# A change to a kernel

A Trainium2 kernel in raw Bass. Each change is traced through the code before it is run; then its result is given, and at the end why.

## The kernel

This version passes the check below. Parts that the changes do not touch are left out, as marked.

~~~python
from contextlib import ExitStack
import concourse.bass as bass
from concourse import mybir
ALU = mybir.AluOpType
ACT = mybir.ActivationFunctionType
AX = mybir.AxisListType
F32 = mybir.dt.float32
F32R = mybir.dt.float32r
BF16 = mybir.dt.bfloat16
I32 = mybir.dt.int32
P = 128
T = 512
# ... lines 13 to 15 left out
BETA_EPS = 1e-6
MASKED = -1e30
def raw(ap):
    return ap.bitcast(F32)
def two_block_kernel(nc, x_in, W_in, conv_w, conv_b, W_g, b_g, forget_base, W_out,
# ... lines 21 to 23 left out
    N, _, D = x_in.shape
    HR = W_out.shape[1]
    C2 = HR // 2
    TAPS = conv_w.shape[2]
    E0, _, I0 = w1.shape
    E1, I1, _ = W1.shape
    R = A1.shape[1]
    NQ, _, DH = Wq.shape
    K0, K1 = 4, 2
    NB = N * J
    SCALE = float(D) ** -0.5
    assert D == P and I0 == 2 * P and I1 == 2 * P and T == x_in.shape[1]
    root = ExitStack()
    scope = [root]
    def sb(name, shape, dt=F32):
        return scope[-1].enter_context(nc.sbuf_tensor(name, shape, dt))
    def ps(name, shape, dt=F32):
        return scope[-1].enter_context(nc.psum_tensor(name, shape, dt))
    def sem(name):
# ... lines 43 to 48 stand in the diff
        return nc.tensor.matmul(dst, w_lo, m_hi, start=False, stop=stop)
    with root:
        xres = sb("xres", [P, NB, D])
        x_hi = sb("x_hi", [P, N * T], F32R)
        x_lo = sb("x_lo", [P, N * T], F32R)
        yT = sb("yT", [P, N * T])
        gT = sb("gT", [P, N * T], F32R)
        ident = sb("ident", [P, P])
        sel = sb("sel", [P, E0, P], F32R)
        s_const0 = sem("const_zeroed")
# ... lines 59 to 62 left out
        with scope[-1], nc.Block() as block:
            @block.sync
            def _(sp):
                for n in range(N):
                    sp.dma_start(xres[:, n * J:(n + 1) * J, :],
                                 x_in[n].rearrange("(j p) d -> p j d", p=P)).then_inc(s_xload, 16)
                sp.wait_ge(s_xload, 16 * N)
# ... lines 70 to 84 left out
        def norm_and_route(tag, E, K, router_load, router_transposed, bias_load):
            scope.append(ExitStack())
            with scope[-1]:
# ... lines 88 to 90 left out
                xn = sb(tag + "xn", [P, 2, J, D])
# ... lines 92 to 121 left out
                s_hi = sem(tag + "x_hi_ready")
# ... lines 123 to 129 left out
                with nc.Block() as block:
# ... lines 131 to 141 left out
                    def _(dve):
# ... lines 143 to 148 left out
                        nc.vector.tensor_scalar(rstd[:], mv[:, :, 1], LN_EPS, None, ALU.add).then_inc(s_var, 1)
# ... lines 150 to 159 left out
                        nc.vector.tensor_tensor(rw_lo[:, 0:E], rw[:, 0:E], raw(rw_hi[:, 0:E]),
                                                ALU.subtract).then_inc(s_rwh, 1)
# ... lines 162 to 164 left out
                        for n in range(N):
                            if n >= 2:
                                dve.wait_ge(s_tr, n - 1)
                            for j in range(J):
                                k = n * J + j
                                nc.vector.tensor_scalar(xn[:, n % 2, j, :], xres[:, k, :], mv[:, k, 0:1],
                                                        rstd[:, k:k + 1], ALU.subtract,
                                                        ALU.mult).then_inc(s_xn, 1)
                            if n >= 1:
                                dve.wait_ge(s_hi, n)
                                nc.vector.tensor_tensor(x_lo[:, (n - 1) * T:n * T], p_x[:, (n - 1) % 2, :],
                                                        raw(x_hi[:, (n - 1) * T:n * T]),
                                                        ALU.subtract).then_inc(s_lo, 1)
                        dve.wait_ge(s_hi, N)
                        nc.vector.tensor_tensor(x_lo[:, (N - 1) * T:N * T], p_x[:, (N - 1) % 2, :],
                                                raw(x_hi[:, (N - 1) * T:N * T]), ALU.subtract).then_inc(s_lo, 1)
# ... lines 181 to 188 left out
                        if bias_load is not None:
                            dve.wait_ge(s_rb, 16)
                            chain(nc.vector.tensor_tensor(lg[:, :, 0:E], p_lg[:, :, 0:E],
                                                          rb[:, 0:E].unsqueeze(1).broadcast_to([P, NB, E]), ALU.add))
# ... lines 193 to 195 left out
                        chain(nc.vector.tensor_tensor(lg[:, :, 0:E], lg[:, :, 0:E], over_experts(mx[:]), ALU.subtract))
                        dve.wait_ge(s_exp, 1)
                        chain(nc.vector.tensor_reduce(out=sm[:], in_=pr[:, :, 0:E], op=ALU.add, axis=AX.X))
                        chain(nc.vector.reciprocal(sm[:], sm[:]))
                        chain(nc.vector.tensor_tensor(pr[:, :, 0:E], pr[:, :, 0:E], over_experts(sm[:]), ALU.mult))
# ... lines 201 to 212 left out
                        chain(nc.vector.tensor_tensor(pr[:, :, 0:E], pr[:, :, 0:E], cut[:, :, 0:E], ALU.mult))
                        chain(nc.vector.tensor_reduce(out=sm[:], in_=pr[:, :, 0:E], op=ALU.add, axis=AX.X))
                        chain(nc.vector.reciprocal(sm[:], sm[:]))
                        chain(nc.vector.tensor_tensor(pr[:, :, 0:E], pr[:, :, 0:E], over_experts(sm[:]), ALU.mult))
                        chain(nc.vector.memset(c2[:], 0.0))
                        chain(nc.vector.tensor_copy(c_hi[:, :, 0:E], pr[:, :, 0:E]))
                        chain(nc.vector.tensor_copy(c2[:, :, 0:E], raw(c_hi[:, :, 0:E])))
                        nc.vector.tensor_tensor(c2[:, :, 16:16 + E], pr[:, :, 0:E], raw(c_hi[:, :, 0:E]),
                                                ALU.subtract).then_inc(s_c2, 1)
                    @block.scalar
                    def _(act):
                        act.wait_ge(s_var, 1)
                        nc.scalar.activation(rstd[:], rstd[:], ACT.Sqrt).then_inc(s_std, 1)
                        for n in range(N):
                            act.wait_ge(s_tr, n + 1)
                            nc.scalar.activation(x_hi[:, n * T:(n + 1) * T], p_x[:, n % 2, :],
                                                 ACT.Copy).then_inc(s_hi, 1)
                        act.wait_ge(s_rt, 3)
                        nc.scalar.activation(pr[:, :, 0:E], lg[:, :, 0:E], ACT.Exp).then_inc(s_exp, 1)
                        for n in range(N):
                            act.wait_ge(s_gt, n + 1)
                            nc.scalar.activation(gT[:, n * T:(n + 1) * T], p_g[:, n % 2, :],
                                                 ACT.Copy).then_inc(s_gc, 1)
                    @block.tensor
                    def _(pe):
# ... lines 238 to 240 left out
                        for n in range(N):
# ... lines 242 to 249 left out
                        for k in range(NB):
                            if k % J == 0:
                                pe.wait_ge(s_lo, k // J + 1)
                            last = mm3(p_lg[:, k, 0:E], x_hi[:, k * P:(k + 1) * P], x_lo[:, k * P:(k + 1) * P],
# ... lines 254 to 256 left out
                        for n in range(N):
# ... lines 258 to 263 left out
            scope.pop()
        norm_and_route("a_", E0, K0, router_w, False,
                       router_b.rearrange("(a e) -> a e", a=1).broadcast_to([P, E0]))
        scope.append(ExitStack())
        with scope[-1]:
            win_raw = sb("win_raw", [C2, 4, D])
            wg_raw = sb("wg_raw", [C2, 4, HR])
            wout_raw = sb("wout_raw", [D, HR])
            win_hi = sb("win_hi", [D, 4, C2], F32R)
# ... lines 273 to 280 stand in the diff
            fb = sb("fb", [C2, 2])
# ... lines 282 to 301 stand in the diff
            p_i = ps("p_i", [P, 2, T])
            s_ld = sem("r_weights_loaded")
            s_wt = sem("r_weights_transposed")
            s_wh = sem("r_weights_high")
            s_wl = sem("r_weights_low")
            s_small = sem("r_small_step")
            s_sp = sem("r_softplus_step")
            pad = TAPS - 1
            with nc.Block() as block:
                @block.sync
                def _(sp):
# ... lines 313 to 316 left out
                    with nc.allow_non_contiguous_dma(reason="a few hundred bias values"):
                        sp.dma_start(cb[:], conv_b.rearrange("(c p) -> p c", p=C2)).then_inc(s_ld, 16)
                        sp.dma_start(bg[:], b_g.rearrange("(c p) -> p c", p=C2)).then_inc(s_ld, 16)
# ... lines 320 to 322 left out
                def _(pe):
                    pe.wait_ge(s_ld, 7 * 16)
                    for c in range(4):
                        last = nc.tensor.transpose(p_gate[:, 0, c * C2:(c + 1) * C2], win_raw[:, c, :],
                                                   ident[0:C2, 0:C2])
                    last.then_inc(s_wt, 1)
                    for hc in range(2):
                        for gc in range(4):
                            last = nc.tensor.transpose(p_f[0:C2, hc, gc * C2:(gc + 1) * C2],
                                                       wg_raw[:, gc, hc * C2:(hc + 1) * C2], ident[0:C2, 0:C2])
                    last.then_inc(s_wt, 1)
                    for hc in range(2):
                        last = nc.tensor.transpose(p_i[0:C2, 0, hc * P:(hc + 1) * P],
                                                   wout_raw[:, hc * C2:(hc + 1) * C2], ident[:])
                    last.then_inc(s_wt, 1)
                splits = [
                    (lambda: win_hi[:].rearrange("p a b -> p (a b)"), lambda: win_lo[:].rearrange("p a b -> p (a b)"),
                     lambda: p_gate[:, 0, 0:4 * C2], 1),
                    (lambda: wg_hi[:, 0:4, :].rearrange("p a b -> p (a b)"), lambda: wg_lo[:, 0:4, :].rearrange("p a b -> p (a b)"),
# ... lines 342 to 349 stand in the diff
                    for hi, lo, src, need in splits:
                        act.wait_ge(s_wt, need)
                        nc.scalar.activation(hi(), src(), ACT.Copy).then_inc(s_wh, 1)
                    act.wait_ge(s_ld, 7 * 16)
                    nc.scalar.activation(spt[:], fb[:], ACT.Abs).then_inc(s_sp, 1)
                    act.wait_ge(s_sp, 1)
                    nc.scalar.activation(spt[:], spt[:], ACT.Exp, scale=-1.0).then_inc(s_sp, 1)
                    act.wait_ge(s_sp, 2)
                    nc.scalar.activation(spt[:], spt[:], ACT.Ln, bias=1.0).then_inc(s_sp, 1)
                @block.vector
                def _(dve):
                    for k, (hi, lo, src, need) in enumerate(splits):
                        dve.wait_ge(s_wh, k + 1)
# ... lines 363 to 369 stand in the diff
                    dve.wait_ge(s_small, 1)
# ... lines 371 to 377 stand in the diff
            s_xl = sem("r_conv_low")
            s_fi = sem("r_gates_projected")
            s_tf = sem("r_forget_tanh")
            s_ti = sem("r_input_tanh")
            s_al = sem("r_alpha")
            s_a2 = sem("r_alpha_squared")
            s_be = sem("r_beta")
            s_gl = sem("r_gelu")
# ... lines 386 to 489 stand in the diff
            s_l = sem(tag + "weights_low")
            return s_h, s_l
# ... lines 492 to 503 stand in the diff
                p_gate = ps(tag + "p_gate", [P, 2, T])
                p_acc = ps(tag + "p_acc", [P, T])
                p_tr = ps(tag + "p_tr", [P, T])
                B = 1 if gated else 2
                s_up = sem(tag + "up_done")
                s_h = sem(tag + "activated")
                s_lin = sem(tag + "linear_gated")
                s_g = sem(tag + "gated")
                s_hi = sem(tag + "gated_high")
                s_lo = sem(tag + "gated_low")
                s_dn = sem(tag + "down_done")
                s_ys = sem(tag + "tile_sum")
                s_tr = sem(tag + "tile_transposed")
                s_xr = sem(tag + "residual_added")
                s_out = sem(tag + "stored")
                def blocks(run):
                    run(0, first=True, last=False)
                    yield 1, N - 1
                    run(N - 1, first=False, last=True)
# ... lines 523 to 529 stand in the diff
                            pe.wait_ge(s_g, q + 1)
                            nc.tensor.matmul(p_gate[:, e % 2, :], sel[:, e, :], gT[:, tile_cols(n)],
                                             start=True, stop=True)
                            pe.wait_ge(s_h, q + 1)
                            for c in range(2):
                                last = mm3(p_up[:, e % B, c, :], up_hi[:, e, c, :], up_lo[:, e, c, :], x_h, x_l)
                            last.then_inc(s_up, 1)
                            if gated:
                                pe.wait_ge(s_g, q + 2)
                                for c in range(2):
                                    last = mm3(p_lin[:, 0, c, :], lin_hi[:, e, c, :], lin_lo[:, e, c, :], x_h, x_l)
                                last.then_inc(s_lin, 1)
                        def down(n, e):
                            pe.wait_ge(s_lo, n * E + e + 3)
                            if e == 0:
                                pe.wait_ge(s_ys, n + 1)
                                for k, b in enumerate((b2_hi, b2_lo)):
# ... lines 547 to 554 stand in the diff
                            pe.wait_ge(s_xr, n + 1)
                            for j in range(J):
                                last = nc.tensor.transpose(p_tr[:, j * P:(j + 1) * P], ys[:, j * P:(j + 1) * P],
                                                           ident[:])
# ... lines 559 to 574 stand in the diff
                        with pe.Fori(1, N - 1) as n:
                            tile(n, False, False)
                        tile(N - 1, False, True)
                    @block.scalar
                    def _(act):
                        act.sem_inc(s_h, B)
                        def activate(n, e):
                            q = n * E + e
                            act.wait_ge(s_up, q + 1)
                            act.wait_ge(s_g, q + 1)
                            for c in range(2):
                                last = nc.scalar.activation(h[:, e % 2, c, :], p_up[:, e % B, c, :], act_fn,
                                                            bias=bias_up[:, e, c:c + 1])
                            last.then_inc(s_h, 1)
                        def high(n, e):
# ... lines 590 to 596 stand in the diff
                            for k in range(1, E + 1):
                                if k < E:
                                    activate(n, k)
                                elif not last:
                                    activate(n + 1, 0)
                                high(n, k - 1)
                        tile(0, True, False)
                        with act.Fori(1, N - 1) as n:
                            tile(n, False, False)
                        tile(N - 1, False, True)
                    @block.vector
                    def _(dve):
                        dve.sem_inc(s_g, 2)
                        dve.sem_inc(s_lo, 2)
                        dve.sem_inc(s_ys, 1)
                        dve.sem_inc(s_xr, 1)
                        def gate(n, e):
                            q = n * E + e
                            dve.wait_ge(s_h, q + B + 1)
                            dve.wait_ge(s_lo, q + 1)
                            if not gated:
                                nc.vector.tensor_tensor(g[:, e % 2, :, :], h[:, e % 2, :, :],
                                                        p_gate[:, e % 2, :].unsqueeze(1).broadcast_to([P, 2, T]),
                                                        ALU.mult).then_inc(s_g, 1)
                            else:
                                nc.vector.tensor_tensor(h[:, e % 2, :, :], h[:, e % 2, :, :],
                                                        p_gate[:, e % 2, :].unsqueeze(1).broadcast_to([P, 2, T]),
                                                        ALU.mult).then_inc(s_hg, 1)
                                dve.wait_ge(s_hg, q + 1)
                                dve.wait_ge(s_lin, q + 1)
                                for c in range(2):
                                    last = nc.vector.scalar_tensor_tensor(
                                        out=g[:, e % 2, c, :], in0=p_lin[:, 0, c, :], scalar=bias_lin[:, e, c:c + 1],
                                        in1=h[:, e % 2, c, :], op0=ALU.add, op1=ALU.mult)
                                last.then_inc(s_g, 1)
                        def low(n, e):
# ... lines 633 to 642 stand in the diff
                            dve.wait_ge(s_tr, n + 1)
                            rows = xres[:, bass.ds(n * J, J), :]
                            nc.vector.tensor_tensor(rows, p_tr[:].rearrange("p (j d) -> p j d", j=J), rows,
                                                    ALU.add).then_inc(s_xr, 1)
                        def tile(n, first, last):
                            if first:
                                gate(n, 0)
                            for k in range(1, E + 1):
                                if k < E:
                                    gate(n, k)
# ... lines 653 to 659 stand in the diff
                            if last:
                                tile_sum(n)
                                residual(n)
                        s_hg = s_halfgated
                        tile(0, True, False)
                        with dve.Fori(1, N - 1) as n:
                            tile(n, False, False)
                        tile(N - 1, False, True)
                    if store:
                        @block.sync
                        def _(sp):
                            with sp.Fori(0, N) as n:
                                sp.wait_ge(s_xr, n + 2)
                                sp.dma_start(out[bass.ds(n, 1)].rearrange("a (j p) d -> p (a j) d", p=P),
                                             xres[:, bass.ds(n * J, J), :]).then_inc(s_out, 16)
                            sp.wait_ge(s_out, 16 * N)
            scope.pop()
        s_halfgated = sem("half_gated")
        def split_parts(parts, s_hi, s_lo, block, before=0, s_before=None):
            @block.scalar
            def _(act):
                if s_before is not None:
                    act.wait_ge(s_before, before)
                for hi, lo, src in parts:
                    nc.scalar.activation(hi, src, ACT.Copy).then_inc(s_hi, 1)
            @block.vector
            def _(dve):
                for k, (hi, lo, src) in enumerate(parts):
                    dve.wait_ge(s_hi, k + 1)
                    nc.vector.tensor_tensor(lo, src, raw(hi), ALU.subtract).then_inc(s_lo, 1)
        scope.append(ExitStack())
        with scope[-1]:
# ... lines 692 to 696 left out
            b2_hi = sb("b2_hi", [P, D], F32R)
            b2_lo = sb("b2_lo", [P, D], F32R)
            scope.append(ExitStack())
            with scope[-1]:
# ... lines 701 to 703 left out
                b2_raw = sb("b2_raw", [P, D])
# ... lines 705 to 710 left out
                with nc.Block() as block:
# ... lines 712 to 728 left out
                    def _(act):
                        act.wait_ge(s_ew, 5 * 16)
                        for hi, lo, src in parts:
                            nc.scalar.activation(hi, src, ACT.Copy).then_inc(s_ewh, 1)
                    @block.vector
                    def _(dve):
                        nc.vector.memset(b2_raw[:], 0.0).then_inc(s_b2z, 1)
                        for k, (hi, lo, src) in enumerate(parts):
                            dve.wait_ge(s_ewh, k + 1)
                            nc.vector.tensor_tensor(lo, src, raw(hi), ALU.subtract).then_inc(s_ewl, 1)
# ... lines 739 to 741 left out
            experts("e0_", E0, w1_hi, w1_lo, b1T, None, None, None, w2_hi, w2_lo, b2_hi, b2_lo, ACT.Gelu, False)
# ... lines 743 to 745 left out
        with scope[-1]:
            wq_raw = sb("wq_raw", [D, NQ, DH])
            wk_raw = sb("wk_raw", [D, DH])
            wv_raw = sb("wv_raw", [D, DH])
            wp_raw = sb("wp_raw", [NQ * DH, D])
            bp_col = sb("bp_col", [D, 1])
            wq_rep = sb("wq_rep", [D, NQ // 2, 2, 4, DH])
            wk_rep = sb("wk_rep", [D, 8, DH])
            wv_rep = sb("wv_rep", [D, 8, DH])
            wq_hi = sb("wq_hi", [D, NQ // 2, P], F32R)
            wq_lo = sb("wq_lo", [D, NQ // 2, P], F32R)
            wk_hi = sb("wk_hi", [D, P], F32R)
            wk_lo = sb("wk_lo", [D, P], F32R)
            wv_hi = sb("wv_hi", [D, P], F32R)
            wv_lo = sb("wv_lo", [D, P], F32R)
            wp_hi = sb("wp_hi", [D, P], F32R)
            wp_lo = sb("wp_lo", [D, P], F32R)
# ... lines 763 to 806 left out
            with nc.Block() as block:
                @block.sync
                def _(sp):
# ... lines 810 to 813 left out
                    with nc.allow_non_contiguous_dma(reason="128 bias values"):
# ... lines 815 to 838 left out
                def _(dve):
                    dve.wait_ge(s_al_, 5 * 16)
                    nc.vector.tensor_copy(wq_rep[:].rearrange("p a b c d -> p (a b) c d"),
                                          wq_raw[:].unsqueeze(2).broadcast_to([D, NQ, 4, DH])).then_inc(s_rep, 1)
                    nc.vector.tensor_copy(wk_rep[:], wk_raw[:].unsqueeze(1).broadcast_to([D, 8, DH])).then_inc(s_rep, 1)
                    nc.vector.tensor_copy(wv_rep[:], wv_raw[:].unsqueeze(1).broadcast_to([D, 8, DH])).then_inc(s_rep, 1)
# ... lines 845 to 850 left out
                    nc.vector.tensor_scalar(q_m[:], bit[:, 0:1], -1.0, None, ALU.mult).then_inc(s_bits, 1)
                    nc.vector.tensor_scalar(k_m[:], bit[:, 1:2], -1.0, None, ALU.mult).then_inc(s_bits, 1)
                    nc.vector.memset(raw(kz[:]), 0.0)
# ... lines 854 to 859 left out
                    for k, (hi, lo, src) in enumerate(wparts):
                        dve.wait_ge(s_th, k + 1)
                        nc.vector.tensor_tensor(lo, src, raw(hi), ALU.subtract).then_inc(s_tl, 1)
                @block.scalar
                def _(act):
                    act.wait_ge(s_rep, 3)
                    act.wait_ge(s_al_, 5 * 16)
                    for hi, lo, src in wparts:
                        nc.scalar.activation(hi, src, ACT.Copy).then_inc(s_th, 1)
# ... lines 869 to 888 left out
            with nc.Block() as block:
                @block.tensor
                def _(pe):
                    with pe.Fori(0, N) as n:
# ... lines 893 to 897 left out
                        for w_hi_, w_lo_ in [(wk_hi[:], wk_lo[:])] + \
                                [(wq_hi[:, g, :], wq_lo[:, g, :]) for g in range(NQ // 2)] + [(wv_hi[:], wv_lo[:])]:
                            claim()
                            mm3(p_a[:], w_hi_, w_lo_, x_h, x_l).then_inc(s_pa, 1)
# ... lines 902 to 948 left out
                        mm3(p_a[:], wp_hi[:], wp_lo[:], at_hi[:], at_lo[:]).then_inc(s_yo, 1)
                @block.scalar
                def _(act):
                    act.sem_inc(s_ex, 1)
                    with act.Fori(0, N) as n:
                        act.wait_ge(s_pa, n * (NQ // 2 + 3) + 1)
                        nc.scalar.activation(ktmp[:], p_a[:], ACT.Copy).then_inc(s_pah, 1)
                        for g in range(NQ // 2):
                            act.wait_ge(s_pa, n * (NQ // 2 + 3) + 2 + g)
                            nc.scalar.activation(qtmp[:], p_a[:], ACT.Copy).then_inc(s_pah, 1)
                        for hd in range(NQ):
# ... lines 960 to 962 left out
                            nc.scalar.activation(ex[:, hd % 2, :], p_st[:, 0:1280], ACT.Exp,
                                                 scale=SCALE).then_inc(s_ex, 1)
                @block.vector
                def _(dve):
                    dve.sem_inc(s_pad, 1)
                    dve.sem_inc(s_mx, 1)
                    dve.sem_inc(s_at, 1)
                    with dve.Fori(0, N) as n:
                        dve.wait_ge(s_pah, n * (NQ // 2 + 1) + 1)
                        for half in range(2):
                            r = slice(64 * half, 64 * half + 64)
                            last = nc.vector.scalar_tensor_tensor(out=kz[r, half, :], in0=raw(ktmp[r, :]), scalar=k_m[r, :],
                                                                  in1=p_a[r, :], op0=ALU.mult, op1=ALU.add)
                        last.then_inc(s_pad, 1)
                        for g in range(NQ // 2):
                            dve.wait_ge(s_pah, n * (NQ // 2 + 1) + 2 + g)
                            nc.vector.scalar_tensor_tensor(out=qs[:, g, :], in0=raw(qtmp[:]), scalar=q_m[:],
                                                           in1=p_a[:], op0=ALU.mult, op1=ALU.add).then_inc(s_pad, 1)
# ... lines 981 to 1000 left out
                        nc.vector.tensor_copy(mx2[:, :, 0:NQ], raw(mx_hi[:])).then_inc(s_m2, 1)
                        nc.vector.tensor_tensor(mx2[:, :, NQ:2 * NQ], mxs[:], raw(mx_hi[:]), ALU.subtract).then_inc(s_m2, 1)
# ... lines 1003 to 1005 left out
                        dve.sem_inc(s_pad, 1)
                        for half in range(2):
# ... lines 1008 to 1012 left out
                            nc.vector.tensor_tensor(at[num, :], p_o[num, :], rd[num, :], ALU.mult).then_inc(s_at, 1)
# ... lines 1014 to 1016 left out
                        nc.vector.tensor_tensor(at_lo[:], at[:], raw(at_hi[:]), ALU.subtract).then_inc(s_all, 1)
                        dve.wait_ge(s_yo, n + 1)
                        nc.vector.tensor_scalar(yT[:, tile_cols(n)], p_a[:], bp_col[:], None,
                                                ALU.add).then_inc(s_pad, 1)
        scope.pop()
        scope.append(ExitStack())
        with scope[-1]:
# ... lines 1024 to 1030 left out
            b2b_hi = sb("b2b_hi", [P, D], F32R)
            b2b_lo = sb("b2b_lo", [P, D], F32R)
            scope.append(ExitStack())
            with scope[-1]:
# ... lines 1035 to 1040 left out
                b2b_raw = sb("b2b_raw", [P, D])
# ... lines 1042 to 1044 left out
                s_z = sem("m_zeroed")
# ... lines 1046 to 1054 left out
                with nc.Block() as block:
# ... lines 1056 to 1060 left out
                    def _(sp):
# ... lines 1062 to 1067 left out
                        sp.wait_ge(s_z, 2)
# ... lines 1069 to 1116 left out
                    def _(act):
                        for s in range(12):
                            act.wait_ge(s_w, s + 1)
                            nc.scalar.activation(target(s)[0], p_w[:, s % 4, :, :], ACT.Copy).then_inc(s_wh, 1)
                        act.wait_ge(s_l, NLD * 16)
                        nc.scalar.activation(b2b_hi[:], b2b_raw[:], ACT.Copy).then_inc(s_wh, 1)
                    @block.vector
                    def _(dve):
                        nc.vector.memset(br[:], 0.0).then_inc(s_z, 1)
                        nc.vector.memset(b2b_raw[:], 0.0).then_inc(s_z, 1)
# ... lines 1127 to 1131 left out
                        for s in range(12):
                            dve.wait_ge(s_wh, s + 1)
                            hi, lo = target(s)
                            nc.vector.tensor_tensor(lo, p_w[:, s % 4, :, :], raw(hi), ALU.subtract).then_inc(s_wl, 1)
                        dve.wait_ge(s_wh, 13)
                        nc.vector.tensor_tensor(b2b_lo[:], b2b_raw[:], raw(b2b_hi[:]), ALU.subtract).then_inc(s_wl, 1)
# ... lines 1138 to 1162 left out
~~~

## The check

Each version is built for the chip and then run in the instruction-level simulator with its race detector on. The run must end, and the outputs must be finite and agree with the reference within bounds. A version can fail by a data race, a semaphore race, a deadlock, NaN or inf, wrong values, a read of memory that it has not written, or a refusal by the build. The simulator fills memory that was never written with NaN and refuses most reads of bytes that still belong to an earlier tile. The race detector takes semaphore waits and drains, with what follows from them, as order. Queue order serves between TensorE's matmuls and transposes, except in the row-tile case below; on another engine it does not order a compute instruction's write after an earlier compute instruction's read, whatever the distance. It also counts as data races, when nothing orders them, two engines on one PSUM bank and 32-partition quadrant, reads included; two matmuls from different row tiles of one tiling mode into one bank and quadrant; and two Pool instructions in which different Q7 cores both read or both write the same 16 partitions, the cores being counted from each operand's start partition. A wait on an engine's compute instruction covers its earlier compute instructions. Most reads of SBUF or PSUM bytes last written under another tensor's name are refused, padding included.

## Change 1, to the kernel above

~~~diff
--- before.py
+++ after.py
@@ -43,6 +43,9 @@
         return root.enter_context(nc.semaphore(name))
     def tile_cols(n):
         return bass.ds(n * T, T)
+    def wait_apart(eng, semaphore, value):
+        eng.wait_ge(semaphore, value)
+        eng.wait_ge(semaphore, 1)
     def mm3(dst, w_hi, w_lo, m_hi, m_lo, start=True, stop=True):
         nc.tensor.matmul(dst, w_hi, m_hi, start=start, stop=False)
         nc.tensor.matmul(dst, w_hi, m_lo, start=False, stop=False)
@@ -273,8 +276,7 @@
             win_lo = sb("win_lo", [D, 4, C2], F32R)
             wg_hi = sb("wg_hi", [C2, 8, C2], F32R)
             wg_lo = sb("wg_lo", [C2, 8, C2], F32R)
-            wo_hi = sb("wo_hi", [C2, 2, D], F32R)
-            wo_lo = sb("wo_lo", [C2, 2, D], F32R)
+            wo = sb("wo", [C2, 2, D])
             cw = sb("cw", [C2, 2, TAPS])
             cb = sb("cb", [C2, 2])
             bg = sb("bg", [C2, 4])
@@ -282,20 +284,19 @@
             kf = sb("kf", [C2, 2])
             spt = sb("spt", [C2, 2])
             one_eps = sb("one_eps", [C2, 1])
-            xp = sb("xp", [C2, 2, 4 + T])
-            xb = sb("xb", [C2, 2, 2, T])
+            xp = sb("xp", [C2, 4, 4 + T])
+            cv = sb("cv", [C2, 2, T])
+            xb = sb("xb", [C2, 4, T])
             xb_hi = sb("xb_hi", [C2, 2, T], F32R)
             xb_lo = sb("xb_lo", [C2, 2, T], F32R)
             tf = sb("tf", [C2, 2, T])
-            ti = sb("ti", [C2, 2, T])
-            al = sb("al", [C2, 2, T])
-            be = sb("be", [C2, 2, T])
-            gl = sb("gl", [C2, 2, T])
+            ti = sb("ti", [C2, 4, T])
+            al = sb("al", [C2, 4, T])
+            be = sb("be", [C2, 4, T])
+            gl = sb("gl", [C2, 4, T])
             xs = sb("xs", [C2, 2, T])
             hs = sb("hs", [C2, 2, T])
             z = sb("z", [C2, 2, T])
-            z_hi = sb("z_hi", [C2, 2, T], F32R)
-            z_lo = sb("z_lo", [C2, 2, T], F32R)
             p_gate = ps("p_gate", [P, 2, T])
             p_xb = ps("p_xb", [P, 2, T])
             p_f = ps("p_f", [P, 2, T])
@@ -342,8 +343,6 @@
                      lambda: p_f[0:C2, 0, 0:4 * C2], 2),
                     (lambda: wg_hi[:, 4:8, :].rearrange("p a b -> p (a b)"), lambda: wg_lo[:, 4:8, :].rearrange("p a b -> p (a b)"),
                      lambda: p_f[0:C2, 1, 0:4 * C2], 2),
-                    (lambda: wo_hi[:].rearrange("p a b -> p (a b)"), lambda: wo_lo[:].rearrange("p a b -> p (a b)"),
-                     lambda: p_i[0:C2, 0, 0:2 * P], 3),
                 ]
                 @block.scalar
                 def _(act):
@@ -363,7 +362,9 @@
                         nc.vector.tensor_tensor(lo(), src(), raw(hi()), ALU.subtract).then_inc(s_wl, 1)
                     dve.wait_ge(s_ld, 7 * 16)
                     nc.vector.memset(xp[:], 0.0)
-                    nc.vector.memset(one_eps[:], 1.0 + BETA_EPS)
+                    nc.vector.memset(one_eps[:], (1.0 + BETA_EPS) / 4)
+                    dve.wait_ge(s_wt, 3)
+                    nc.vector.tensor_copy(wo[:].rearrange("p a b -> p (a b)"), p_i[0:C2, 0, 0:2 * P])
                     nc.vector.tensor_scalar(bg[:], bg[:], 0.5, None, ALU.mult)
                     nc.vector.tensor_scalar(kf[:], fb[:], 0.0, None, ALU.max).then_inc(s_small, 1)
                     dve.wait_ge(s_sp, 3)
@@ -371,7 +372,8 @@
                     nc.vector.tensor_tensor(kf[:], kf[:], spt[:], ALU.add).then_inc(s_small, 1)
                     dve.wait_ge(s_small, 2)
                     nc.vector.tensor_scalar(kf[:], kf[:], -ALPHA_SCALE / 2, None, ALU.mult).then_inc(s_small, 1)
-            s_proj = sem("r_projected")
+            s_a = sem("r_input_projected")
+            s_g = sem("r_gate_projected")
             s_xp = sem("r_conv_input")
             s_xb = sem("r_conv_step")
             s_xh = sem("r_conv_high")
@@ -386,104 +388,155 @@
             s_u = sem("r_scan_input_step")
             s_h = sem("r_scanned")
             s_z = sem("r_gated")
-            s_zh = sem("r_gated_high")
-            s_zl = sem("r_gated_low")
             s_y = sem("r_output")
             s_yc = sem("r_output_stored")
+            def both(buf, n):
+                return buf[:, bass.ds((n % 2) * 2, 2), :]
+            def chunk(buf, n, c):
+                return buf[:, bass.ds((n % 2) * 2 + c, 1), :]
             with nc.Block() as block:
                 @block.tensor
                 def _(pe):
-                    def project(n):
+                    def project_input(n):
                         for c in range(2):
                             last = mm3(p_xb[0:C2, c, :], win_hi[:, 2 + c, :], win_lo[:, 2 + c, :],
                                        x_hi[:, tile_cols(n)], x_lo[:, tile_cols(n)])
-                        last.then_inc(s_proj, 1)
+                        last.then_inc(s_a, 1)
                     def project_gate(n):
                         for c in range(2):
                             last = mm3(p_gate[0:C2, c, :], win_hi[:, c, :], win_lo[:, c, :],
                                        x_hi[:, tile_cols(n)], x_lo[:, tile_cols(n)])
-                        last.then_inc(s_proj, 1)
-                    with pe.Fori(0, N) as n:
-                        pe.wait_ge(s_yc, n + 1)
-                        project(n)
-                        project_gate(n)
+                        last.then_inc(s_g, 1)
+                    def gates(n):
                         pe.wait_ge(s_xl, n + 1)
+                        pe.wait_ge(s_ti, 2 * n + 1)
                         for gc in range(4):
                             dst = (p_f if gc < 2 else p_i)[0:C2, gc % 2, :]
                             for hc in range(2):
                                 last = mm3(dst, wg_hi[:, 4 * hc + gc, :], wg_lo[:, 4 * hc + gc, :],
                                            xb_hi[:, hc, :], xb_lo[:, hc, :], start=hc == 0, stop=hc == 1)
                         last.then_inc(s_fi, 1)
-                        pe.wait_ge(s_zl, n + 1)
+                    def output(n):
+                        pe.wait_ge(s_z, n + 1)
                         for hc in range(2):
-                            last = mm3(p_xb[:, 0, :], wo_hi[:, hc, :], wo_lo[:, hc, :], z_hi[:, hc, :], z_lo[:, hc, :],
-                                       start=hc == 0, stop=hc == 1)
+                            last = nc.tensor.matmul(p_xb[:, 0, :], wo[:, hc, :], z[:, hc, :],
+                                                    start=hc == 0, stop=hc == 1)
                         last.then_inc(s_y, 1)
+                    def turn(n, before=True, after=2):
+                        gates(n)
+                        if before:
+                            pe.wait_ge(s_xp, n + min(after, 1) + 1)
+                            output(n - 1)
+                        if after == 2:
+                            pe.wait_ge(s_xp, n + 2)
+                            pe.wait_ge(s_yc, n + 1)
+                            project_input(n + 2)
+                        if after >= 1:
+                            pe.wait_ge(s_gl, n + 1)
+                            project_gate(n + 1)
+                    project_input(0)
+                    project_gate(0)
+                    pe.wait_ge(s_xp, 1)
+                    project_input(1)
+                    turn(0, before=False)
+                    with pe.Fori(1, N - 2) as n:
+                        turn(n)
+                    turn(N - 2, after=1)
+                    turn(N - 1, after=0)
+                    pe.wait_ge(s_yc, N)
+                    output(N - 1)
                 @block.scalar
                 def _(act):
                     act.sem_inc(s_yc, 1)
-                    with act.Fori(0, N) as n:
-                        act.wait_ge(s_proj, 2 * n + 1)
-                        nc.scalar.activation(xp[:, :, pad:pad + T], p_xb[0:C2, :, :], ACT.Copy).then_inc(s_xp, 1)
-                        act.wait_ge(s_proj, 2 * n + 2)
-                        nc.scalar.activation(gl[:], p_gate[0:C2, :, :], ACT.Gelu).then_inc(s_gl, 1)
+                    act.sem_inc(s_ti, 1)
+                    def conv_input(n):
+                        wait_apart(act, s_a, n + 1)
+                        nc.scalar.activation(xp[:, bass.ds((n % 2) * 2, 2), pad:pad + T], p_xb[0:C2, :, :],
+                                             ACT.Copy).then_inc(s_xp, 1)
+                    def gelu(n):
+                        wait_apart(act, s_g, n + 1)
+                        nc.scalar.activation(both(gl, n), p_gate[0:C2, :, :], ACT.Gelu).then_inc(s_gl, 1)
+                    def gates(n):
                         act.wait_ge(s_fi, n + 1)
                         for c in range(2):
                             nc.scalar.activation(tf[:, c, :], p_f[0:C2, c, :], ACT.Tanh, bias=bg[:, c:c + 1],
                                                  scale=0.5).then_inc(s_tf, 1)
                         for c in range(2):
-                            nc.scalar.activation(ti[:, c, :], p_i[0:C2, c, :], ACT.Tanh, bias=bg[:, 2 + c:3 + c],
-                                                 scale=0.5).then_inc(s_ti, 1)
+                            nc.scalar.activation(chunk(ti, n, c), p_i[0:C2, c:c + 1, :], ACT.Tanh,
+                                                 bias=bg[:, 2 + c:3 + c], scale=0.5).then_inc(s_ti, 1)
                         for c in range(2):
-                            act.wait_ge(s_tf, 2 * n + c + 1)
-                            nc.scalar.activation(al[:, c, :], tf[:, c, :], ACT.Exp, bias=kf[:, c:c + 1],
+                            wait_apart(act, s_tf, 2 * n + c + 1)
+                            nc.scalar.activation(chunk(al, n, c), tf[:, c:c + 1, :], ACT.Exp, bias=kf[:, c:c + 1],
                                                  scale=kf[:, c:c + 1]).then_inc(s_al, 1)
-                        act.wait_ge(s_al, 2 * n + 2)
-                        nc.scalar.activation(be[:], al[:], ACT.Square).then_inc(s_a2, 1)
-                        act.wait_ge(s_a2, n + 1)
-                        nc.scalar.activation(be[:], be[:], ACT.Sqrt, bias=one_eps[:, 0:1],
-                                             scale=-1.0).then_inc(s_be, 1)
-                        act.wait_ge(s_y, n + 1)
+                        wait_apart(act, s_al, 2 * n + 2)
+                        nc.scalar.activation(both(be, n), both(al, n), ACT.Square).then_inc(s_a2, 1)
+                        wait_apart(act, s_a2, n + 1)
+                        nc.scalar.activation(both(be, n), both(be, n), ACT.Sqrt, bias=one_eps[:, 0:1],
+                                             scale=-0.25).then_inc(s_be, 1)
+                    def store(n):
+                        wait_apart(act, s_y, n + 1)
                         nc.scalar.activation(yT[:, tile_cols(n)], p_xb[:, 0, :], ACT.Copy).then_inc(s_yc, 1)
+                    def turn(n, before=True, after=2):
+                        gates(n)
+                        if before:
+                            store(n - 1)
+                        if after == 2:
+                            conv_input(n + 2)
+                        if after >= 1:
+                            gelu(n + 1)
+                    conv_input(0)
+                    gelu(0)
+                    conv_input(1)
+                    turn(0, before=False)
+                    with act.Fori(1, N - 2) as n:
+                        turn(n)
+                    turn(N - 2, after=1)
+                    turn(N - 1, after=0)
+                    store(N - 1)
                 @block.vector
                 def _(dve):
-                    with dve.Fori(0, N) as n:
+                    def convolve(n):
                         dve.wait_ge(s_xp, n + 1)
                         for k in range(TAPS):
                             for c in range(2):
-                                tap = xp[:, c, pad - k:pad - k + T]
+                                tap = xp[:, bass.ds((n % 2) * 2 + c, 1), pad - k:pad - k + T]
                                 w = cw[:, c, TAPS - 1 - k:TAPS - k]
+                                steps = [cv[:, c:c + 1, :], chunk(xb, n, c)]
                                 if k == 0:
-                                    nc.vector.tensor_scalar(xb[:, 0, c, :], tap, w, cb[:, c:c + 1], ALU.mult,
+                                    nc.vector.tensor_scalar(steps[0], tap, w, cb[:, c:c + 1], ALU.mult,
                                                             ALU.add).then_inc(s_xb, 1)
                                 else:
-                                    dve.wait_ge(s_xb, 2 * TAPS * n + 2 * (k - 1) + c + 1)
-                                    nc.vector.scalar_tensor_tensor(out=xb[:, k % 2, c, :], in0=tap, scalar=w,
-                                                                   in1=xb[:, (k - 1) % 2, c, :], op0=ALU.mult,
+                                    dve.wait_ge(s_xb, n * (2 * TAPS) + 2 * (k - 1) + c + 1)
+                                    nc.vector.scalar_tensor_tensor(out=steps[k % 2], in0=tap, scalar=w,
+                                                                   in1=steps[1 - k % 2], op0=ALU.mult,
                                                                    op1=ALU.add).then_inc(s_xb, 1)
-                        conv = xb[:, (TAPS - 1) % 2, :, :]
-                        dve.wait_ge(s_xb, 2 * TAPS * n + 2 * TAPS)
-                        nc.vector.tensor_copy(xb_hi[:], conv).then_inc(s_xh, 1)
+                        dve.wait_ge(s_xb, n * (2 * TAPS) + 2 * TAPS)
+                    def split(n):
+                        nc.vector.tensor_scalar(xb_hi[:], both(xb, n), 1.0, None, ALU.mult).then_inc(s_xh, 1)
                         dve.wait_ge(s_xh, n + 1)
-                        nc.vector.tensor_tensor(xb_lo[:], conv, raw(xb_hi[:]), ALU.subtract).then_inc(s_xl, 1)
-                        dve.wait_ge(s_ti, 2 * n + 2)
-                        nc.vector.scalar_tensor_tensor(out=xs[:], in0=ti[:], scalar=1.0, in1=conv, op0=ALU.add,
-                                                       op1=ALU.mult).then_inc(s_u, 1)
+                        nc.vector.tensor_tensor(xb_lo[:], both(xb, n), raw(xb_hi[:]), ALU.subtract).then_inc(s_xl, 1)
+                    def scan(n):
+                        dve.wait_ge(s_ti, 2 * n + 3)
+                        nc.vector.scalar_tensor_tensor(out=xs[:], in0=both(ti, n), scalar=1.0, in1=both(xb, n),
+                                                       op0=ALU.add, op1=ALU.mult).then_inc(s_u, 1)
                         dve.wait_ge(s_u, 2 * n + 1)
                         dve.wait_ge(s_be, n + 1)
-                        nc.vector.scalar_tensor_tensor(out=xs[:], in0=xs[:], scalar=0.5, in1=be[:], op0=ALU.mult,
-                                                       op1=ALU.mult).then_inc(s_u, 1)
+                        nc.vector.tensor_tensor(xs[:], xs[:], both(be, n), ALU.mult).then_inc(s_u, 1)
                         dve.wait_ge(s_u, 2 * n + 2)
                         for c in range(2):
-                            nc.vector.tensor_tensor_scan(hs[:, c, :], al[:, c, :], xs[:, c, :], 0.0, ALU.mult,
-                                                         ALU.add).then_inc(s_h, 1)
+                            nc.vector.tensor_tensor_scan(hs[:, c, :], al[:, bass.ds((n % 2) * 2 + c, 1), :].rearrange(
+                                "p a t -> p (a t)"), xs[:, c, :], 0.0, ALU.mult, ALU.add).then_inc(s_h, 1)
                         dve.wait_ge(s_h, 2 * n + 2)
                         dve.wait_ge(s_gl, n + 1)
-                        nc.vector.tensor_tensor(z[:], gl[:], hs[:], ALU.mult).then_inc(s_z, 1)
-                        dve.wait_ge(s_z, n + 1)
-                        nc.vector.tensor_copy(z_hi[:], z[:]).then_inc(s_zh, 1)
-                        dve.wait_ge(s_zh, n + 1)
-                        nc.vector.tensor_tensor(z_lo[:], z[:], raw(z_hi[:]), ALU.subtract).then_inc(s_zl, 1)
+                        nc.vector.tensor_tensor(z[:], both(gl, n), hs[:], ALU.mult).then_inc(s_z, 1)
+                    convolve(0)
+                    split(0)
+                    with dve.Fori(0, N - 1) as n:
+                        convolve(n + 1)
+                        dve.wait_ge(s_fi, n + 1)
+                        split(n + 1)
+                        scan(n)
+                    scan(N - 1)
         scope.pop()
         def split_weights(tag, parts):
             s_h = sem(tag + "weights_high")
@@ -492,12 +545,14 @@
         def experts(tag, E, up_hi, up_lo, bias_up, lin_hi, lin_lo, bias_lin, dn_hi, dn_lo, b2_hi, b2_lo, act_fn,
                     store):
             gated = lin_hi is not None
+            LAG = 3
+            BUFS = 4
             scope.append(ExitStack())
             with scope[-1]:
                 h = sb(tag + "h", [P, 2, 2, T])
                 g = sb(tag + "g", [P, 2, 2, T])
-                g_hi = sb(tag + "g_hi", [P, 2, 2, T], F32R)
-                g_lo = sb(tag + "g_lo", [P, 2, 2, T], F32R)
+                g_hi = sb(tag + "g_hi", [P, BUFS, 2, T], F32R)
+                g_lo = sb(tag + "g_lo", [P, BUFS, 2, T], F32R)
                 ys = sb(tag + "ys", [P, T])
                 p_up = ps(tag + "p_up", [P, 2, 2, T]) if not gated else ps(tag + "p_up", [P, 1, 2, T])
                 p_lin = ps(tag + "p_lin", [P, 1, 2, T]) if gated else None
@@ -523,7 +578,7 @@
                 with nc.Block() as block:
                     @block.tensor
                     def _(pe):
-                        pe.sem_inc(s_dn, 2)
+                        pe.sem_inc(s_dn, BUFS)
                         def up(n, e):
                             q = n * E + e
                             x_h, x_l = x_hi[:, tile_cols(n)], x_lo[:, tile_cols(n)]
@@ -547,8 +602,8 @@
                                     nc.tensor.matmul(p_acc[:], b[:], gT[:, tile_cols(n)],
                                                      start=k == 0, stop=False)
                             for c in range(2):
-                                last = mm3(p_acc[:], dn_hi[:, e, c, :], dn_lo[:, e, c, :], g_hi[:, e % 2, c, :],
-                                           g_lo[:, e % 2, c, :], start=False, stop=(e == E - 1 and c == 1))
+                                last = mm3(p_acc[:], dn_hi[:, e, c, :], dn_lo[:, e, c, :], g_hi[:, e % BUFS, c, :],
+                                           g_lo[:, e % BUFS, c, :], start=False, stop=(e == E - 1 and c == 1))
                             last.then_inc(s_dn, 1)
                         def turn_back(n):
                             pe.wait_ge(s_ys, n + 2)
@@ -559,16 +614,16 @@
                             last.then_inc(s_tr, 1)
                         def tile(n, first, last):
                             if first:
-                                up(n, 0)
-                                up(n, 1)
-                            for k in range(2, E + 2):
+                                for e in range(LAG):
+                                    up(n, e)
+                            for k in range(LAG, E + LAG):
                                 if k < E:
                                     up(n, k)
                                 elif not last:
                                     up(n + 1, k - E)
-                                if k == 5 and not first:
+                                if k == 6 and not first:
                                     turn_back(n - 1)
-                                down(n, k - 2)
+                                down(n, k - LAG)
                             if last:
                                 turn_back(n)
                         tile(0, True, False)
@@ -590,7 +645,7 @@
                             q = n * E + e
                             act.wait_ge(s_g, q + 3)
                             act.wait_ge(s_dn, q + 1)
-                            nc.scalar.activation(g_hi[:, e % 2, :, :], g[:, e % 2, :, :], ACT.Copy).then_inc(s_hi, 1)
+                            nc.scalar.activation(g_hi[:, e % BUFS, :, :], g[:, e % 2, :, :], ACT.Copy).then_inc(s_hi, 1)
                         def tile(n, first, last):
                             if first:
                                 activate(n, 0)
@@ -633,10 +688,11 @@
                             q = n * E + e
                             dve.wait_ge(s_hi, q + 1)
                             dve.wait_ge(s_dn, q + 1)
-                            nc.vector.tensor_tensor(g_lo[:, e % 2, :, :], g[:, e % 2, :, :], raw(g_hi[:, e % 2, :, :]),
+                            nc.vector.tensor_tensor(g_lo[:, e % BUFS, :, :], g[:, e % 2, :, :],
+                                                    raw(g_hi[:, e % BUFS, :, :]),
                                                     ALU.subtract).then_inc(s_lo, 1)
                         def tile_sum(n):
-                            dve.wait_ge(s_dn, n * E + E + 2)
+                            dve.wait_ge(s_dn, n * E + E + BUFS)
                             dve.wait_ge(s_xr, n + 1)
                             nc.vector.tensor_tensor(ys[:], p_acc[:], yT[:, tile_cols(n)], ALU.add).then_inc(s_ys, 1)
                         def residual(n):
@@ -653,7 +709,7 @@
                                 elif not last:
                                     gate(n + 1, 0)
                                 low(n, k - 1)
-                                if not first and k == 1:
+                                if not first and k == 2:
                                     tile_sum(n - 1)
                                 if not first and k == 6:
                                     residual(n - 1)
~~~

### Trace

1. Hunks in order.
- `wait_apart`: a wait on the value, then a second on 1 of the same semaphore.
- `wo_hi`/`wo_lo` become one fp32 `wo`. `xp`, `ti`, `al`, `be`, `gl` grow to four chunks; `xb` becomes `[C2, 4, T]`; `cv` is new; `z_hi`, `z_lo` go. `xs`, `hs`, `z`, `tf`, `xb_hi`, `xb_lo` stay single.
- Preparation: the wo split goes; DVE copies `p_i` into `wo`; `one_eps` is divided by 4.
- `s_proj` becomes `s_a` and `s_g`; `s_zh`, `s_zl` go.
- The PE, ACT and DVE recurrent loops are pipelined over `n`.
- Experts: `LAG = 3`, `BUFS = 4`; `g_hi`/`g_lo` get four slots; `turn_back` moves to k == 6 and `tile_sum` to k == 2.

2. Preparation. Is `wo` written from finished PSUM? `dve.wait_ge(s_wt, 3)` precedes the copy, and the third `s_wt` follows the `p_i` transposes. The block's end precedes its reader. `wo` and `z` are both plain fp32, a legal matmul pair with PSUM output. With `one_eps` at a quarter and `scale=-0.25`, Sqrt gives half of the old beta, which replaces the removed factor 0.5.

3. Space. In bytes per partition: `xp` +4128, `cv` +4096, four chunked buffers +16384, `z_hi`/`z_lo` -8192, `wo` -1024, about +15 KiB in all. The experts gain 16 KiB. N is not printed, so the total cannot be formed. PSUM shapes are unchanged.

4. `p_xb` in the steady state. Turn 0: `project_input(1)` follows `wait_ge(s_xp, 1)`, so `conv_input(0)` has read. Turn n waits for `s_xp >= n+2`, so `conv_input(n+1)` has read before `output(n-1)` writes bank 0. Then `wait_ge(s_yc, n + 1)`: one initial increment plus stores 0..n-1 makes n+1, so `store(n-1)` has read before `project_input(n+2)`. Closed for turns 0 to N-3.

5. `p_xb` at the tail. Turn N-2 has `after=1`: it does `output(N-3)` and no `project_input`, hence no `s_yc` wait. Turn N-1 does `gates(N-1)`, waits `s_xp >= N`, then `output(N-2)` waits `s_z >= N-1` and writes bank 0.
Is `store(N-3)`, which reads that bank on ACT, finished? The last `s_yc` wait was N-2, in turn N-3, which covers `store(N-4)`. `s_ti >= 2N-1` and `s_z >= N-1` lead to ACT `gates(N-2)`, whose Sqrt is issued before `store(N-3)`. `s_gl >= N-1` leads to `gelu(N-2)`, earlier still. No printed wait orders `output(N-2)` after `store(N-3)`. This is an unordered PE write against an ACT read of one PSUM bank.

6. `p_f`, `p_i`, `p_gate`. `gates(n)` waits `s_ti >= 2n+1`: one initial increment plus 2n tanh results, so tile n-1 has been read, with the `tf` activations earlier on the same engine. `project_gate(n+1)` waits `s_gl >= n+1`, so `gelu(n)` is done. Closed by those waits.

7. Double-slotted buffers. `conv_input(n+2)` overwrites the `xp` slot of n: `s_a >= n+3` comes from PE after `gates(n)`, which waited `s_xl >= n+1`, after `convolve(n)`. Ordered. `gelu(n+1)` overwrites the `gl` slot of n-1: PE issued `project_gate(n+1)` after `output(n-1)` waited `s_z >= n`. Ordered. `ti`, `al`, `be` of n follow `s_fi >= n+1`, which follows `output(n-2)`'s wait `s_z >= n-1`. Ordered.

8. `cv`, `xb`, `xb_hi`. The steps wait on `s_xb` for tap k-1 of the same c, and the final wait is `n * (2 * TAPS) + 2 * TAPS`. `xb` of n-1 is last read by the first `xs` instruction of `scan(n-1)`, covered by that scan's `s_u` wait before `convolve(n+1)` writes. `split(n+1)` overwrites `xb_hi`/`xb_lo` after `wait_ge(s_fi, n + 1)`, so PE `gates(n)` has read them.

9. `z`, still one buffer. Writer: DVE `nc.vector.tensor_tensor(z[:], both(gl, n), hs[:], ALU.mult)` in `scan(n)`. Reader: PE `output(n-1)`, now in turn n after `gates(n)`. What makes z(n) wait for the read of z(n-1)?
By hand at n = 1: PE turn 1 issues `gates(1)` (`s_fi` = 2), waits `s_xp >= 3`, waits `s_z >= 1`, then `output(0)` reads `z`. DVE in trip n = 1: `convolve(2)` waits `s_xp >= 3`, which ACT raises in `conv_input(2)` of turn 0; then `s_fi >= 2`; `split(2)`; `scan(1)` waits `s_ti >= 5`, `s_u >= 3`, `s_be >= 2`, `s_u >= 4`, `s_h >= 4`, `s_gl >= 2`, and writes `z`.

10. Does one of those waits pass through `output(0)`? `s_fi` = 2 is raised by `gates(1)`, issued before `output(0)`. `s_ti` = 5 and `s_be` = 2 come from ACT `gates(1)`, which needs only `s_fi >= 2` and precedes `store(0)`. `s_gl` = 2 is `gelu(1)` of ACT turn 0, fed by PE `project_gate(1)` in turn 0. DVE never waits on `s_y` or `s_yc`. The removed loop was sequential per tile: its next projection waited for `s_yc`. So `output(0)`'s read of `z` and z(1)'s write are unordered, and likewise in every later trip. In practice the output probably reads early, so the values may survive; the detector goes by waits.

11. Recurrent deadlock? PE turn n needs z(n-1), from DVE trip n-1, after `split(n)`. DVE trip n needs `s_fi` n+1 from PE `gates(n)`, issued before `output(n-1)`. ACT `store(n-1)` follows `gates(n)`. In trip 1 every wait refers to work earlier in this order. No cycle.

12. Experts. With `s_dn` starting at 4, `high(q)` at `q + 1` means `down(q-4)` is done, the former user of slot q % 4. That needs E to be a multiple of 4; E's value is not printed. `tile_sum(n-1)` waits nE + 4: all of tile n-1. PE reaches `down(n-1, E-1)` after `up(n, 2)`, which needs at most `gate(n, 1)`, before DVE's `tile_sum` at k == 2. `up(n, 3)` needs at most `gate(n, 2)`, also before `tile_sum`, and `down(n, 0)` then gets `s_ys >= n+1`. At k == 6 `up(n, 6)` needs at most `gate(n, 5)`, before `residual`. No cycle found.

13. Ranking. The missing order on `z` (steps 9 and 10) is met from tile 1 on any schedule; the tail race on `p_xb` (step 5) comes later. Neither depends on a left-out line. The race detector should report a data race, first on `z` between PE and DVE.

Verdict before the run: it fails with a data race (chance of passing: 4 in 100).

### Result

The version failed with a data race.

~~~text
RaceCondition: Single-core race (core 0)
WRITE(z) without proper synchronization with prior op READ(z) which is PE instruction #253, but this WRITE is only synchronized with PE instructions through #252.
Prior Instruction I-786 :  PE Matmult wait:S[r_gated]>=R[PE_PE___fori_745_i_snap_748] out=[dt.float32@p_xb_set:[[1024, 128], [1, 512]]] in=[dt.float32@z_set:[[1024, 96], [1, 512]], dt.float32@wo_set:[[256, 96], [1, 128]]] start_tensor_calc=True stop_tensor_calc=False tile_size=(128, 128) tile_position=(0, 0) 
Current Instruction I-1247 : DVE TensorTensor out=[dt.float32@z_set:[[1024, 96], [1, 1024]]] in=[dt.float32@gl_set:R[DVE_tmp_1248][[2048, 96], [1, 1024]], dt.float32@hs_set:[[1024, 96], [1, 1024]]] op=AluOpType.mult  update:S[r_gated]++1
~~~

## Trying a fix

Steps 9 and 10 found this fault: READ(z), PE #253, is `output(n - 1)`; the unsynchronized WRITE(z), DVE I-1247, is the multiply in `scan(n)`, ordered only through PE #252. `scan` must wait for `s_y`. Step 5's tail race on `p_xb` needs its own `s_yc` wait.

~~~diff
--- before.py
+++ after.py
@@ -427,4 +427,6 @@
                         if before:
                             pe.wait_ge(s_xp, n + min(after, 1) + 1)
+                            if after == 0:
+                                pe.wait_ge(s_yc, n)
                             output(n - 1)
                         if after == 2:
@@ -528,4 +530,5 @@
                                 "p a t -> p (a t)"), xs[:, c, :], 0.0, ALU.mult, ALU.add).then_inc(s_h, 1)
                         dve.wait_ge(s_h, 2 * n + 2)
+                        dve.wait_ge(s_y, n)
                         dve.wait_ge(s_gl, n + 1)
                         nc.vector.tensor_tensor(z[:], both(gl, n), hs[:], ALU.mult).then_inc(s_z, 1)
~~~

`s_y >= n` means outputs 0 to n-1 have read `z`; at n = 0 it passes at once. In turn N-1, `s_yc >= N-1` counts the initial one and stores 0 to N-3. Neither wait closes a cycle: `output(n-1)` needs only z(n-1), and `store(N-3)` only `output(N-3)`. No space is added. The remaining risk is a hidden fault in the expert pipeline, whose four slots assume that E is a multiple of 4. Chance of passing: 86 in 100.

The patched version passed the check.

The run confirms the pair of waits under the check; it was not run on a chip. The patch cures both gaps. z(n) can no longer be written before `output(n - 1)` has read, so that overlap goes. No run tested the `s_yc` wait alone. "needs only z(n-1)" is false: `output(n - 1)` also follows PE `gates(n)` and waits on `s_xp`, and `store(N-3)` follows ACT `gates(N-2)`; neither closes a cycle.

## Why change 1 failed

The deciding rule is the check's: semaphore waits, with what follows from them, make order, and a wait reached through an instruction issued before the read does not cover that read.

In the passing kernel PE read `z_hi` and `z_lo`, not `z`, and `pe.wait_ge(s_yc, n + 1)` before `project(n)` made each tile wait for the previous output.

The Trainium skill's architecture overview calls unsynchronised access to one memory by independent engines a real hazard, so a chip could read a mixed `z`; not run.

The trace in hindsight. The trace's forecast was right; steps 9 and 10 decided it, and the message bears them out. Step 5's second fault was not run to a report, but its count holds: the last `s_yc` wait before `output(N-2)` was for N-2. The patched version does not have it, since its new wait asks for N-1 there. Step 4 places `project_input(1)` in turn 0, but the code issues it before `turn(0, before=False)`; the order it states holds. Step 12 rests on E being a multiple of 4, which is not printed; the pass agrees with it. Step 10's "probably reads early" is a guess.

To carry over. When a pipelining change delays a reader on one engine while its buffer stays single, trace the waits before the next write back to instructions, and check that at least one leads to the delayed read itself or to work ordered after it.
